# A change to a kernel

A Trainium2 kernel in raw Bass. Each change is traced through the code before it is run; then its result is given, and at the end why.

## The inputs

From the reference program:

~~~python
kernel_name = 'mk_hybrid_d1_jaxref_r4_9bca28'
~~~

The reference program's inputs, by name, type and shape:

~~~text
L0_attn_a_x: float32 [8, 1024, 256]
L0_attn_a_Wq: float32 [256, 256]
L0_attn_a_Wk: float32 [64, 256]
L0_attn_a_Wv: float32 [64, 256]
L0_attn_a_Wo: float32 [256, 256]
L0_attn_a_E: float32 [255, 16]
L0_attn_b_wq: float32 [256, 256]
L0_attn_b_bq: float32 [256]
L0_attn_b_wk: float32 [256, 256]
L0_attn_b_bk: float32 [256]
L0_attn_b_wv: float32 [256, 256]
L0_attn_b_bv: float32 [256]
L0_attn_b_wo: float32 [256, 256]
L0_attn_b_bo: float32 [256]
L0_ffn_w_router: float32 [256, 32]
L0_ffn_w_gate: float32 [32, 256, 256]
L0_ffn_w_up: float32 [32, 256, 256]
L0_ffn_w_down: float32 [32, 256, 256]
~~~

## The kernel

This version passes the check below. Parts that the changes do not touch are left out, as marked.

~~~python
from contextlib import ExitStack
import concourse.bass as bass
from concourse import mybir
F32 = mybir.dt.float32
BF16 = mybir.dt.bfloat16
F32R = mybir.dt.float32r
I32 = mybir.dt.int32
U32 = mybir.dt.uint32
ALU = mybir.AluOpType
ACT = mybir.ActivationFunctionType
AX = mybir.AxisListType
P = 128
B, T, D = 8, 1024, 256
N = B * T
NT = N // P
H, HD = 16, 16
G = 4
HG = H // G
MAX_POS = 128
NREL = 2 * MAX_POS - 1
EPS = 1e-5
E = 32
CAP = 320
CHUNK = 512
# ... lines 25 to 31 stand in the diff
STEPS = 16
BODY = 4
MOVES = 8
def semaphores(nc, names, **rings):
    stack, made = ExitStack(), {}
    for name in names.split():
        made[name] = stack.enter_context(nc.semaphore(name))
    every = list(made.values())
    for name, n in rings.items():
        made[name] = [stack.enter_context(nc.semaphore(f"{name}{k}")) for k in range(n)]
        every += made[name]
    def give_back():
        with nc.Block() as block:
            @block.sync
            def _(sp):
                for handle in every:
                    sp.sem_clear(handle)
        stack.close()
    return made, give_back
def wait(eng, sem, count):
    if not isinstance(count, int) or count > 0:
        eng.wait_ge(sem, count)
def wait_apart(eng, s, sem, count):
    wait(eng, sem, count)
    if not isinstance(count, int):
        eng.sem_inc(s["passed"], 1)
def load_transposed(nc, kind, weights, ident):
    s, give_back = semaphores(nc, "w_read w_turned w_copied")
    with ExitStack() as ctx:
# ... lines 61 to 63 left out
        with nc.Block() as block:
            @block.sync
            def _(sp):
                for k, (w, _, _) in enumerate(weights):
                    rows = min(P, w.shape[0])
                    sp.dma_start(raws[k][0:rows, 0:w.shape[0] // rows, :],
                                 w.rearrange("(a p) d -> p a d", p=rows)).then_inc(s["w_read"], 16)
            @block.tensor
            def _(pe):
                pe.wait_ge(s["w_read"], 16 * len(weights))
                for n, (k, a) in enumerate(jobs):
                    rows = min(P, weights[k][0].shape[0])
                    wait(pe, s["w_copied"], n - 1)
# ... lines 77 to 82 left out
            def _(dve):
                for n, (k, a) in enumerate(jobs):
                    w, out, view = weights[k]
                    rows = min(P, w.shape[0])
# ... lines 87 to 101 left out
        last = nc.vector.bn_stats(stats[:, t, :], xc[:, t, :])
# ... lines 103 to 105 left out
        last = nc.vector.bn_aggr(mv[:, t, :], stats[:, t, :])
# ... lines 107 to 113 left out
        last = nc.vector.tensor_scalar(xn[:, t, :], xc[:, t, :], mv[:, t, 0:1], rstd[:, 2, t:t + 1],
                                       ALU.subtract, ALU.mult)
    last.then_inc(s["xn_ready"], 1)
def project(nc, kind, x_dram, X, w, Q, K, V, ident, clear=None, tail=None):
    A = kind == "A"
# ... lines 119 to 121 left out
    s, give_back = semaphores(nc, "w_in bias_in stat var dev rec xn_ready turned xt_ready mm v_mm q1 qf r1"
                   " v_ready bias_row bias_mm bias_col ones passed scaled combined", x_in=2, parts_out=4, v_out=2)
    with ExitStack() as ctx:
        def sb(name, shape, dt=F32):
            return ctx.enter_context(nc.sbuf_tensor(f"{kind}p_{name}", shape, dt))
        def psum(name, shape):
            return ctx.enter_context(nc.psum_tensor(f"{kind}p_{name}", shape, F32))
# ... lines 129 to 152 left out
        with nc.Block() as block:
# ... lines 154 to 164 left out
            def _(dve):
# ... lines 166 to 178 left out
                rows = nk if A else P
                nc.vector.tensor_copy(bcol[0:rows, 0:2 if A else 4], pT[0:rows, 0, 0:2 if A else 4]).then_inc(s["bias_col"], 1)
            @block.tensor
            def _(pe):
                pe.wait_ge(s["bias_row"], 1)
                rows = nk if A else P
# ... lines 185 to 205 left out
        with nc.Block() as block:
            @block.sync
            def _(sp):
                def load(c, half, b):
                    wait_apart(sp, s, s["xn_ready"], c - 1)
                    sp.dma_start(xin[:, half, :, :],
                                 x_dram[b, half * HALF:(half + 1) * HALF, :]
                                 .rearrange("(t p) d -> p t d", p=P)).then_inc(s["x_in"][half], 16)
                def store(c, half, b):
# ... lines 215 to 219 left out
                    tok = slice(half * HALF, (half + 1) * HALF)
                    for m, (_, rows, _, _) in enumerate(tensors):
# ... lines 222 to 226 left out
                            dst = [K[m - 2, b * 2 + a, :, :, tok] for a in (0, 1)]
                            src = [parts[a * 32:(a + 1) * 32, m, :, :].bitcast(F32) for a in (0, 1)]
                        for o, i_ in zip(dst, src):
                            sp.dma_start(o.rearrange("s p t -> p s t"), i_).then_inc(s["parts_out"][m], 16)
                def clear_rows(c, half, b):
# ... lines 232 to 242 stand in the diff
                    sp.wait_ge(s["v_out"][half], 16 * 2 * B)
            @block.vector
            def _(dve):
                def combine_chunk(c, half, b):
                    _, gate, _, moved, before = tail
                    for t in range(CT):
                        wait_apart(dve, s, moved[half * CT + t], before + 16 * (b + 1))
                    nc.vector.tensor_tensor(yt[:, half, :, :], yt[:, half, :, :], gate[:, bass.ds(c * CT, CT)]
                                            .unsqueeze(2).broadcast_to([P, CT, D]), ALU.mult).then_inc(s["scaled"], 1)
                    wait_apart(dve, s, s["scaled"], c + 1)
                    rows = X[:, bass.ds(c * CT, CT), :]
                    nc.vector.tensor_tensor(rows, rows, yt[:, half, :, :], ALU.add).then_inc(s["combined"], 1)
# ... lines 255 to 263 left out
                def split(c, half, b):
                    dve.wait_ge(s["v_mm"], c + 1)
                    wait(dve, s["v_out"][half], 16 * 2 * b)
# ... lines 267 to 274 left out
                    for m, (prod, rows, scale, col) in enumerate(tensors):
                        dve.wait_ge(s["mm"], len(products) * c + (prod + 1))
                        wait(dve, s["r1"], M * c + (m + 1 - M))
                        nc.vector.tensor_scalar(full[0:rows, m, :], pR[prod][0:rows, :], scale,
                                                0.0 if col is None else bcol[0:rows, col:col + 1],
                                                ALU.mult, ALU.add).then_inc(s["qf"], 1)
                chunks(dve, [(1, norm), (0, split)] + ([] if A else [(2, combine_chunk)]))
            @block.scalar
            def _(act):
# ... lines 284 to 286 left out
                def copy(c, half, b):
                    act.wait_ge(s["turned"], c + 1)
                    wait(act, s["v_mm"], c - 1)
                    nc.scalar.copy(xT[:, half, :, :], pT[:, :, :]).then_inc(s["xt_ready"], 1)
                def first_parts(c, half, b):
                    for m, (prod, rows, scale, col) in enumerate(tensors):
                        act.wait_ge(s["qf"], M * c + (m + 1))
                        wait(act, s["parts_out"][m], (2 * b + half) * (32 if A and m > 1 else 16))
# ... lines 295 to 297 left out
            def _(pool):
                def split(c, half, b):
                    for m, (prod, rows, scale, col) in enumerate(tensors):
                        pool.wait_ge(s["q1"], M * c + (m + 1))
                        nc.gpsimd.tensor_tensor(parts[0:rows, m, 1, :], full[0:rows, m, :],
                                                parts[0:rows, m, 0, :].bitcast(F32), ALU.subtract).then_inc(s["r1"], 1)
                def gather(c, half, b):
                    yd, _, gidx, moved, _ = tail
                    wait(pool, s["combined"], c - 1)
# ... lines 307 to 316 left out
            def _(pe):
                def turn(c, half, b):
                    pe.wait_ge(s["xn_ready"], c + 1)
                    wait(pe, s["xt_ready"], c)
# ... lines 321 to 325 left out
                def multiply(c, half, b):
                    pe.wait_ge(s["xt_ready"], c + 1)
                    wait(pe, s["v_ready"], c)
# ... lines 329 to 333 left out
                    wait(pe, s["qf"], M * c)
                    for k, (wT, at, rows) in enumerate(products):
                        for d in range(2):
                            last = nc.tensor.matmul(pR[k][0:rows, :], wT[:, d, at:at + rows],
# ... lines 338 to 340 left out
    give_back()
WIN = KT
WINDOWS = UNITS * WIN
K2 = 3 * HD
KZ = 62
K2M = KZ + 2
NREL2 = NREL - 1
HEADS = (0, 2, 1, 3)
LEAD_MAX = 13
LEAD_REL = 20
# ... lines 351 to 356 stand in the diff
        for ahead, every, step in stages:
            if 0 <= k + ahead < WINDOWS and (k + ahead) % every == 0:
                step(k + ahead)
def ring_places(A):
# ... lines 361 to 373 stand in the diff
        diff = ctx.enter_context(nc.sbuf_tensor("e_diff", [HD, NREL2], F32))
        parts = ctx.enter_context(nc.sbuf_tensor("e_parts", [HD, 2, NREL2], F32R))
        pt = ctx.enter_context(nc.psum_tensor("e_pt", [P, 2, P], F32))
        with nc.Block() as block:
            @block.sync
# ... lines 379 to 389 stand in the diff
            def _(pe):
                pe.wait_ge(s["e_in"], 32)
                nc.tensor.transpose(pt[0:HD, 0, :], raw[:, 0, :], identF[:, :])
                nc.tensor.transpose(pt[0:HD, 1, 0:NREL - P], raw[0:NREL - P, 1, :],
# ... lines 394 to 399 stand in the diff
                nc.vector.tensor_scalar(diff[:, :], eT[:, 1:NREL], eT[:, 0:1], None, ALU.subtract).then_inc(s["e_diff"], 1)
                dve.wait_ge(s["e_diff"], 1)
                nc.vector.tensor_copy(parts[:, 0, :], diff[:, :]).then_inc(s["e_high"], 1)
                dve.wait_ge(s["e_high"], 1)
                nc.vector.tensor_tensor(parts[:, 1, :], diff[:, :], parts[:, 0, :].bitcast(F32),
                                        ALU.subtract).then_inc(s["e_low"], 1)
    give_back()
def attend(nc, kind, Q, K, V, OV, RD, emb, RR, MD, identF, residual=None):
    A = kind == "A"
# ... lines 409 to 415 stand in the diff
    at_ring = ring_places(A)
    with ExitStack() as ctx:
        def sb(name, shape, dt=F32):
            return ctx.enter_context(nc.sbuf_tensor(f"{kind}a_{name}", shape, dt))
        def psum(name, shape):
            return ctx.enter_context(nc.psum_tensor(f"{kind}a_{name}", shape, F32))
        qs = sb("qs", [P, BODY, 2, HALF], F32R)
        ks = sb("ks", [P, 3, 2, T], F32R)
        vals = sb("vals", [P, 2, KT, NV, VW])
        probs = sb("probs", [P, 2, HG, HALF])
        osb = sb("osb", [P, 2, HALF])
        sums, inv = sb("sums", [P, 2, SUMS]), sb("inv", [P, 2, SUMS])
        bo = sb("bo", [P, D]) if residual else None
        nm = sb("nm", [P, 2, HG * 4])
        ms = sb("ms", [P, 2, HG * 4], F32R)
# ... lines 431 to 438 stand in the diff
        pE = psum("pE", [P, RING, HALF])
        pM = psum("pM", [P, MAXRING, HALF])
        pO = psum("pO", [P, HALF])
        with nc.Block() as block:
            @block.vector
            def _(dve):
                for half in (32, 96):
                    nc.vector.memset(ks[half:half + 32, :, :, :].bitcast(F32), 1.0)
                    nc.vector.memset(qs[half:half + 32, :, :, :].bitcast(F32), 0.0)
        def place(g):
            u, w = divmod(g, WIN)
            return u, w, (u // 4, (u // 2) % 2, u % 2)
        def window(block):
# ... lines 452 to 460 stand in the diff
            @block.sync
            def _(sp):
                def load_queries(g):
                    u, _, (body, jj, qh) = place(g)
                    if u >= BODY:
                        sp.wait_ge(s["pe_full"], at_ring["s", WIN * (u - BODY + 1) - 1, 3] + 1)
                    src = Q.rearrange("i s (d a p) t -> i p s d a t", d=HD, p=2)
                    for p in range(2):
                        for at, part in enumerate((0, 0, 1)):
                            row = 64 * p + at * HD
                            sp.dma_start(qs[row:row + HD, u % BODY, :, :].bitcast(F32),
                                         src[body, p, part, :, 2 * jj:2 * jj + 2, qh * HALF:(qh + 1) * HALF]
                                         ).then_inc(s["qs_in"][u % BODY], 16)
                def load_keys(g):
                    u, _, (body, jj, _) = place(g)
                    if u >= 6:
                        sp.wait_ge(s["pe_full"], at_ring["s", WIN * (u - 4) - 1, 3] + 1)
                    slot = (u // 2) % 3
                    for p in range(2):
                        for at, part in enumerate((0, 1, 0)):
                            row = 64 * p + at * HD
                            if A:
                                src = K.rearrange("v i s (d g) t -> i s g d v t", d=HD)[body, part, jj]
                            else:
                                src = K.rearrange("i s (d a p) t -> i s p d a t", d=HD, p=2)[
                                    body, part, p, :, 2 * jj:2 * jj + 2, :]
                            sp.dma_start(ks[row:row + HD, slot, :, :].bitcast(F32), src).then_inc(s["ks_in"][slot], 16)
                def load_values(g):
                    u, _, (body, jj, _) = place(g)
                    wait(sp, s["probs_used"], WIN * (u - 2))
# ... lines 491 to 504 stand in the diff
                    sp.dma_start(bias[:, g % BIASES, :, :], src).then_inc(s["bias_in"][g % BIASES], 16)
                def store_max(g):
                    u = g // WIN
                    sp.wait_ge(s["pe_free"], at_ring["t", u] + 1)
                    sp.dma_start(MD[u % BODY], mT[:, :].bitcast(F32)).then_inc(s["md_out"], 16)
                def load_max(g):
                    u = g // WIN
                    sp.wait_ge(s["md_out"], 16 * (u + 1))
                    src = MD.rearrange("b (s a p r) q -> b p s a r q", s=2, a=2, p=2)
                    for p in range(2):
                        row = 64 * p + KZ
                        sp.dma_start(qs[row:row + 2, u % BODY, :, :].bitcast(F32).rearrange("s a (r q) -> s a r q", q=P),
                                     src[u % BODY, p]).then_inc(s["m_in"][u % BODY], 16)
# ... lines 518 to 521 left out
                def load_sums(g):
                    body = g // (BODY * WIN)
                    for k in range(2):
                        sp.wait_ge(s["od_out"][k], 16 * BODY // 2 * (body + 1))
# ... lines 526 to 532 left out
                if residual:
                    sp.dma_start(bo[:, :], residual[1].rearrange("(a n) -> a n", a=1)
                                 .broadcast_to([P, D])).then_inc(s["bias_row"], 16)
# ... lines 536 to 541 left out
                sp.wait_ge(s["rd_out"], 16 * UNITS // BODY)
            @block.tensor
            def _(pe):
                def scores(n):
                    def step(g):
                        u, w, (_, _, qh) = place(g)
                        h, row = HEADS[n], 64 * (HEADS[n] % 2)
                        if w == 0 and n == 0:
                            pe.wait_ge(s["m_in"][u % BODY], 32 * (u // BODY + 1))
                        wait(pe, s["pe_free"], at_ring["s", g, n] - RING + 1)
                        out = pE[:, at_ring["s", g, n] % RING, :]
                        keys = ks[row:row + K2M, (u // 2) % 3]
                        if not A:
                            nc.tensor.matmul(out, keys[:, h // 2, w * P:(w + 1) * P], qs[row:row + K2M, u % BODY, h // 2, :],
                                             start=True, stop=True).then_inc(s["pe_full"], 1)
                            return
                        left = [b for b in range(4) if 4 * qh + b >= w + 2]
                        right = [b for b in range(4) if 4 * qh + b <= w - 2]
                        for v, blocks in ((0, left), (1, right)):
                            if blocks:
                                cols = slice(blocks[0] * P, (blocks[-1] + 1) * P)
                                last = nc.tensor.matmul(out[:, cols], keys[:, v, w * P:(w + 1) * P],
                                                        qs[row:row + K2M, u % BODY, h // 2, cols], start=True, stop=True)
                        if len(left) + len(right) == 4:
                            last.then_inc(s["pe_full"], 1)
                    return step
                def near_scores(n):
                    def step(g):
                        u, w, (_, _, qh) = place(g)
                        blocks = [b for b in range(4) if abs(w - 4 * qh - b) <= 1]
                        if w == 0 and n == 0:
                            pe.wait_ge(s["band_ready"], 2 * (u + 1))
                        for b in blocks:
                            r = w - 4 * qh - b
                            last = nc.tensor.transpose(pE[:, at_ring["s", g, n] % RING, b * P:(b + 1) * P],
                                                       near[:, u % BANDS, HEADS[n], b, (r + 1) * P:(r + 2) * P], identF[:, :])
                        if blocks:
                            last.then_inc(s["pe_full"], 1)
                    return step
                def maximum(odd, half):
                    def step(g):
                        u, w, (_, _, qh) = place(g)
                        h, qb, row = 2 * (w // 4) + odd, w % 4, 64 * odd
                        bank = 2 * reduced(u, h, qb) // PARTS - 2 + half
                        out = pM[:, bank % MAXRING, :]
                        if w == 0 and odd and half == 0:
                            pe.wait_ge(s["qs_in"][u % BODY], 96 * (u // BODY + 1))
                            if u % 2 == 0:
                                pe.wait_ge(s["ks_in"][(u // 2) % 3], 96 * (u // 6 + 1))
                        if A:
                            wait(pe, s["max_free"], bank - MAXRING + 1)
                        elif half == 0:
                            wait(pe, s["max_free"], (bank - MAXRING) // 2 + 1)
                        query = qs[row:row + KZ, u % BODY, h // 2, qb * P:(qb + 1) * P]
                        keys = ks[row:row + KZ, (u // 2) % 3]
                        if not A:
                            last = nc.tensor.matmul(out, query, keys[:, h // 2, half * HALF:(half + 1) * HALF],
                                                    start=True, stop=True)
                        else:
                            q = 4 * qh + qb
                            runs, col = [], 0
                            for v, first, n in ((1, q + 2, KT - q - 2), (0, 0, min(q + 2, KT))):
                                while n > 0:
                                    m = min(n, 4 - col % 4)
                                    runs.append((col, v, first, m))
                                    col, first, n = col + m, first + m, n - m
                            for c, v, first, m in runs:
                                if c // 4 == half:
                                    last = nc.tensor.matmul(out[:, (c % 4) * P:(c % 4 + m) * P], query,
                                                            keys[:, v, first * P:(first + m) * P], start=True, stop=True)
                        if A or half == 1:
                            last.then_inc(s["max_full"], 1)
# ... lines 614 to 628 stand in the diff
                        if u % 2 == 0:
                            pe.wait_ge(s["v_in"][jj], 16 * (u // 4 + 1))
                        wait(pe, s["ot_copied"], u)
                    pe.wait_ge(s["pe_free"], at_ring["s", g, 3] + 1)
                    for h in range(HG):
                        last = nc.tensor.matmul(pO[h * VW:(h + 1) * VW, :], vals[:, jj, w, 0 if A else h, :],
                                                probs[:, g % 2, h, :], start=(w == 0), stop=(w == WIN - 1),
                                                tile_position=(0, h * VW))
                    last.then_inc(s["probs_used"], 1)
                def turn_max(g):
                    u = g // WIN
                    pe.wait_ge(s["ms_ready"], u + 1)
                    wait(pe, s["pe_free"], at_ring["t", u] - RING + 1)
# ... lines 642 to 653 stand in the diff
                def maximum(g):
                    u, w, (_, _, qh) = place(g)
                    if A and w == 0:
                        wait(dve, s["band_ready"], 2 * (u - 1))
                        if u >= BANDS:
                            dve.wait_ge(s["pe_full"], at_ring["s", WIN * (u - BANDS + 1) - 1, 3] + 1)
                    qb = w % 4
                    for odd in (1, 0):
                        h = 2 * (w // 4) + odd
                        at = h * 4 + qb
                        bank = 2 * reduced(u, h, qb) // PARTS - 2
                        first, second = (pM[:, (bank + half) % MAXRING, :] for half in range(2))
                        if not A:
                            both = pM[:, bank % MAXRING:bank % MAXRING + 2, :].rearrange("p a k -> p (a k)")
                            dve.wait_ge(s["max_full"], reduced(u, h, qb))
                            nc.vector.reduce_max(nm[:, u % 2, at:at + 1], both, AX.X, negate=True).then_inc(s["max_free"], 1)
                            continue
                        dve.wait_ge(s["max_full"], reduced(u, h, qb) - 1)
                        nc.vector.reduce_max(mpart[:, u % 2, at, 0:1], first, AX.X).then_inc(s["max_free"], 1)
                        dve.wait_ge(s["max_full"], reduced(u, h, qb))
                        blocks = window(4 * qh + qb)
# ... lines 675 to 683 stand in the diff
                        dve.wait_ge(s["max_free"], 2 * PARTS * (g + 1))
                        if A:
                            of = slice(2 * (w - 3), 2 * (w + 1))
                            nc.vector.reduce_max(nm[:, u % 2, of], mpart[:, u % 2, of, :], AX.X,
                                                 negate=True).then_inc(s["nm_ready"], 1)
                    if w == WIN - 1:
                        if A:
                            dve.wait_ge(s["nm_ready"], 2 * (u + 1))
                        if u > 0:
                            dve.wait_ge(s["pe_free"], at_ring["t", u - 1] + 1)
                        nc.vector.tensor_copy(ms[:, 0, :], nm[:, u % 2, :]).then_inc(s["ms_hi"], 1)
                        dve.wait_ge(s["ms_hi"], u + 1)
                        nc.vector.tensor_tensor(ms[:, 1, :], nm[:, u % 2, :], ms[:, 0, :].bitcast(F32),
                                                ALU.subtract).then_inc(s["ms_ready"], 1)
                def invert(g):
                    body = g // (BODY * WIN)
                    dve.wait_ge(s["sums_in"], 16 * (body + 1))
                    wait(dve, s["rd_out"], 16 * (body - 1))
                    nc.vector.reciprocal(inv[:, body % 2, :], sums[:, body % 2, :]).then_inc(s["inverted"], 1)
                windows([(LEAD_MAX, 1, maximum), (-BODY * WIN - 9, BODY * WIN, invert)])
# ... lines 704 to 712 stand in the diff
                    pool.wait_ge(s["nm_ready"], 2 * u + two + 1)
                    edge, lo = (0, P) if qh == 0 else (3, 0)
                    rest = slice(1, 4) if qh == 0 else slice(0, 3)
                    for h in (2 * two, 2 * two + 1):
                        m = nm[:, u % 2, h * 4:(h + 1) * 4]
                        one = near[:, u % BANDS, h, edge, lo:lo + 2 * P]
                        nc.gpsimd.tensor_tensor(one, one, m[:, edge:edge + 1].broadcast_to([P, 2 * P]), ALU.add)
                        three = near[:, u % BANDS, h, rest, :]
                        last = nc.gpsimd.tensor_tensor(three, three, m[:, rest].unsqueeze(2).broadcast_to([P, 3, 3 * P]), ALU.add)
                    last.then_inc(s["band_ready"], 1)
                if residual:
                    pool.wait_ge(s["bias_row"], 16)
                    for t in range(0, NT, CT):
# ... lines 726 to 732 stand in the diff
                    def step(g):
                        act.wait_ge(s["pe_full"], at_ring["s", g, n] + 1)
                        if n == 0:
                            wait(act, s["probs_used"], g - 1)
                        nc.scalar.activation(probs[:, g % 2, HEADS[n], :], pE[:, at_ring["s", g, n] % RING, :],
                                             ACT.Exp).then_inc(s["pe_free"], 1)
# ... lines 739 to 747 stand in the diff
                    act.wait_ge(s["pe_full"], at_ring["t", u] + 1)
                    wait(act, s["md_out"], 16 * u)
                    nc.scalar.copy(mT[:, :], pE[0:2 * HG * 4, at_ring["t", u] % RING, 0:P]).then_inc(s["pe_free"], 1)
                def copy_out(g):
                    u = g // WIN
# ... lines 753 to 762 stand in the diff
        for ahead, step in stages:
            if 0 <= k + ahead < 2 * B:
                step(k + ahead)
def after_attention(nc, kind, x_dram, X, OV, RD, w, identF, BUF, gate, gidx, sent, before):
    A = kind == "A"
    BN = 4
    s, give_back = semaphores(
        nc, "w_in divided wo_mm added stats aggr var dev rec shifts xn_ready moved_on turned xt_ready"
        " routed shifted mask iota set choosing ranking oh cum ranked row placed weighed",
        o_in=BN, d_in=BN, x_in=2)
    with ExitStack() as ctx:
        def sb(name, shape, dt=F32):
            return ctx.enter_context(nc.sbuf_tensor(f"{kind}o_{name}", shape, dt))
        def psum(name, shape):
            return ctx.enter_context(nc.psum_tensor(f"{kind}o_{name}", shape, F32))
# ... lines 778 to 806 left out
        with nc.Block() as block:
# ... lines 808 to 827 left out
            def _(dve):
# ... lines 829 to 840 left out
                def add(c):
# ... lines 842 to 901 left out
            def _(pool):
                def place(c):
                    first, rank, row, past, last_row = choice[:, c % 2, 0, :], choice[:, c % 2, 1, :], *(
# ... lines 905 to 908 left out
                    nc.gpsimd.tensor_scalar(row, first, float(CAP), float(E * CAP - 1), ALU.mult, ALU.add).then_inc(s["row"], 1)
                    pool.wait_ge(s["row"], 4 * c + 1)
                    nc.gpsimd.tensor_tensor(row, row, rank, ALU.add)
                    nc.gpsimd.tensor_scalar(past, gate[:, here], -65536.0, 65536.0, ALU.mult, ALU.add).then_inc(s["row"], 1)
                    pool.wait_ge(s["row"], 4 * c + 2)
                    nc.gpsimd.tensor_tensor(row, row, past, ALU.add).then_inc(s["row"], 1)
                    pool.wait_ge(s["row"], 4 * c + 3)
                    nc.gpsimd.tensor_scalar(last_row, row, float(E * CAP - 1), None, ALU.min).then_inc(s["row"], 1)
# ... lines 917 to 930 left out
                nc.gpsimd.affine_select(out=upper[:, :], in_=upper[:, :], compare_op=ALU.is_ge, fill=0.0,
                                        base=0, pattern=[[1, P]], channel_multiplier=-1).then_inc(s["mask"], 1)
# ... lines 933 to 936 left out
            def _(act):
# ... lines 938 to 940 left out
                def normalize(c):
                    r = rstd[:, c % 2]
                    act.wait_ge(s["shifts"], c + 1)
                    for t in range(CT):
                        if c >= BN:
                            act.wait_ge(sent[c % BN * CT + t], before + 16 * (c // BN))
                        last = nc.scalar.activation(xn[:, c % BN, t, :], X[:, c * CT + t, :], ACT.Identity,
                                                    bias=r[:, 3, t:t + 1], scale=r[:, 2, t:t + 1])
# ... lines 949 to 953 left out
                def add_normalized(c):
                    r = rstd[:, c % 2]
                    for t in range(CT):
                        last = nc.scalar.activation(X[:, c * CT + t, :], X[:, c * CT + t, :], ACT.Identity,
                                                    bias=r[:, 3, t:t + 1], scale=r[:, 4, t:t + 1])
# ... lines 959 to 1003 left out
def experts(nc, name, w, BUF, YD, identF):
    R = 4
# ... lines 1006 to 1009 left out
    s, give_back = semaphores(nc, "x_turned xt_ready gu_mm silu hidden down_mm y_ready passed", in_x=R, in_w=R, y_out=2)
    with ExitStack() as ctx:
        def sb(label, shape, dt=F32):
            return ctx.enter_context(nc.sbuf_tensor(f"{name}_{label}", shape, dt))
# ... lines 1014 to 1019 left out
        def psum(label, shape):
            return ctx.enter_context(nc.psum_tensor(f"{name}_{label}", shape, F32))
# ... lines 1022 to 1036 left out
        with nc.Block() as block:
# ... lines 1038 to 1094 left out
            def _(act):
                def copy(e, slot, body):
                    act.wait_ge(s["x_turned"], e + 1)
                    wait(act, s["gu_mm"], 2 * (e - 1))
                    nc.scalar.copy(xT[:, slot % 2, :, :], pT[:, :, 0:CAP]).then_inc(s["xt_ready"], 1)
# ... lines 1100 to 1105 left out
            def _(dve):
# ... lines 1107 to 1112 left out
                def copy(e, slot, body):
                    dve.wait_ge(s["down_mm"], e + 1)
                    wait(dve, s["y_out"][slot % 2], 32 * (2 * body + slot // 2))
                    nc.vector.tensor_copy(y[:, slot % 2, 0:FULL, :], pY[:, 0:FULL, :])
                    nc.vector.tensor_copy(y[0:LASTR, slot % 2, FULL, :], pY[0:LASTR, FULL, :]).then_inc(s["y_ready"], 1)
                expert_loop(dve, [(0, multiply), (-1, copy)])
    give_back()
def combine(nc, X, YD, gate, gidx, out, moved, before):
    R = MOVES
    s, give_back = semaphores(nc, "combined", out_sent=4)
    with ExitStack() as ctx:
        yt = ctx.enter_context(nc.sbuf_tensor("final_yt", [P, R, D], F32))
        with nc.Block() as block:
# ... lines 1126 to 1140 left out
            def _(sp):
                rows = out.rearrange("b (t p) d -> p (b t) d", p=P)
# ... lines 1143 to 1149 left out
def block_kernel(nc, x, a_wq, a_wk, a_wv, a_wo, emb, b_wq, b_bq, b_wk, b_bk, b_wv, b_bv, b_wo, b_bo,
# ... lines 1151 to 1158 left out
    RR = nc.dram_tensor("relative_rows", (2, STEPS, P, RELROW), F32).ap()
    MD = nc.dram_tensor("maxima", (BODY, 2 * HG * 4, P), F32).ap()
    BUF = nc.dram_tensor("expert_in", (E * CAP, D), F32).ap()
    YD = nc.dram_tensor("expert_out", (E * CAP, D), F32).ap()
    with ExitStack() as ctx:
        def sb(name, shape, dt=F32):
            return ctx.enter_context(nc.sbuf_tensor(name, shape, dt))
        identF = sb("identF", [P, P])
        gate, gidx = sb("gate", [P, NT]), sb("gidx", [P, NT], U32)
        s, give_back = semaphores(nc, "id_zero id_one")
        once = ExitStack()
        zeros = once.enter_context(nc.sbuf_tensor("zeros", [P, CAP * E * D // P // (2 * B)], F32))
        clearing, clearing_done = semaphores(nc, "zeroed")
        with nc.Block() as block:
            @block.gpsimd
            def _(pool):
                nc.gpsimd.memset(identF[:, :], 0.0).then_inc(s["id_zero"], 1)
                pool.wait_ge(s["id_zero"], 1)
                nc.gpsimd.affine_select(out=identF[:, :], in_=identF[:, :], compare_op=ALU.not_equal,
                                        fill=1.0, base=0, pattern=[[-1, P]],
                                        channel_multiplier=1).then_inc(s["id_one"], 1)
# ... lines 1180 to 1192 left out
        X = sb("X", [P, NT, D])
        moved = [ctx.enter_context(nc.semaphore(f"moved{k}")) for k in range(MOVES)]
        sent = [ctx.enter_context(nc.semaphore(f"sent{k}")) for k in range(2 * MOVES)]
        for kind, w, before in (("A", wa, 0), ("B", wb, 16 * (NT // (2 * MOVES)))):
            if kind == "B":
                project(nc, "B", None, X, wb, Q, KB, VB, identF,
                        tail=(YD, gate, gidx, moved, 0))
# ... lines 1200 to 1224 left out
~~~

## The check

Each version is built for the chip and then run in the instruction-level simulator with its race detector on. The run must end, and the outputs must be finite and agree with the reference within bounds. A version can fail by a data race, a semaphore race, a deadlock, NaN or inf, wrong values, a read of memory that it has not written, or a refusal by the build. The simulator fills memory that was never written with NaN and refuses most reads of bytes that still belong to an earlier tile.

## Change 1, to the kernel above

~~~diff
--- before.py
+++ after.py
@@ -25,7 +25,6 @@
 CT = CHUNK // P
 KT = T // P
 VW = 2 * HD
-REL = NREL - 1 + P
 RELROW = 512
 UNITS = B * G * 2
 HALF = T // 2
@@ -232,11 +231,12 @@
                     zeros, zeroed, buf, rel_rows = clear
                     rows = buf.rearrange("(b h p r) d -> b h p (r d)", b=B, h=2, p=P)
                     sp.dma_start(rows[b, half], zeros[:, 0:rows.shape[3]]).then_inc(zeroed, 16)
-                    left = rel_rows.rearrange("a (b s) p c -> a b p s c", b=B)[half, b, :, :, 0:P + 1]
-                    sp.dma_start(left, zeros[:, 0:2 * (P + 1)].rearrange("p (s c) -> p s c", s=2)).then_inc(zeroed, 16)
+                    rows = rel_rows.rearrange("a (b s) p c -> a b p s c", b=B)[half, b]
+                    for edge in (slice(0, P + 1), slice(P + NREL, RELROW)):
+                        sp.dma_start(rows[:, :, edge], zeros[:, 0:2 * (P + 1)].rearrange("p (s c) -> p s c", s=2)).then_inc(zeroed, 16)
                 chunks(sp, ([(2, load)] if A else []) + [(0, store)] + ([(0, clear_rows)] if clear else []))
                 if clear:
-                    sp.wait_ge(clear[1], 2 * 16 * 2 * B)
+                    sp.wait_ge(clear[1], 3 * 16 * 2 * B)
                 for m in range(M):
                     sp.wait_ge(s["parts_out"][m], 16 * 2 * B * (2 if A and m > 1 else 1))
                 for half in range(2):
@@ -351,6 +351,8 @@
 LEAD_TURN = 5
 BANDS = 3
 BIASES = 8
+RELS = 6
+LEAD_TAIL = 16
 SUMS = 2 * 2 * HG * HALF // P
 def windows(stages):
     for k in range(-3 * WIN - 1, WINDOWS + 2 * WIN):
@@ -361,13 +363,13 @@
     found = {}
     def put(*what):
         found[what] = len(found)
-    windows(([(LEAD_REL, 1, lambda g: put("r", g))] if A else [])
-            + [(0, 1, lambda g: put("s", g, 0)), (0, 1, lambda g: put("s", g, 1)),
-               (0, 1, lambda g: put("s", g, 2)), (0, 1, lambda g: put("s", g, 3)),
-               (LEAD_TURN, WIN, lambda g: put("t", g // WIN))])
+    windows([(0, 1, lambda g: put("s", g, 0)), (0, 1, lambda g: put("s", g, 1)),
+             (0, 1, lambda g: put("s", g, 2)), (0, 1, lambda g: put("s", g, 3))]
+            + ([(LEAD_REL, 1, lambda g: put("r", g))] if A else [])
+            + [(LEAD_TURN, WIN, lambda g: put("t", g // WIN))])
     return found
 def relative_parts(nc, emb, rel, identF):
-    s, give_back = semaphores(nc, "e_in e_turned e_copied e_diff e_high e_low e_placed")
+    s, give_back = semaphores(nc, "e_in e_cleared e_turned e_copied e_diff e_high e_low e_placed")
     with ExitStack() as ctx:
         raw = ctx.enter_context(nc.sbuf_tensor("e_raw", [P, 2, HD], F32))
         eT = ctx.enter_context(nc.sbuf_tensor("e_T", [HD, 2 * P], F32))
@@ -379,11 +381,12 @@
             def _(sp):
                 sp.dma_start(raw[:, 0, :], emb[0:P, :]).then_inc(s["e_in"], 16)
                 sp.dma_start(raw[0:NREL - P, 1, :], emb[P:NREL, :]).then_inc(s["e_in"], 16)
+                sp.wait_ge(s["e_cleared"], 1)
                 sp.wait_ge(s["e_low"], 1)
                 for p in range(2):
                     for at, part in enumerate((0, 1, 0)):
                         row = 64 * p + at * HD
-                        sp.dma_start(rel[row:row + HD, :].bitcast(F32),
+                        sp.dma_start(rel[row:row + HD, p, :].bitcast(F32),
                                      parts[:, part, :].bitcast(F32)).then_inc(s["e_placed"], 16)
                 sp.wait_ge(s["e_placed"], 16 * 6)
             @block.tensor
@@ -394,6 +397,7 @@
                                     identF[0:NREL - P, 0:NREL - P]).then_inc(s["e_turned"], 1)
             @block.vector
             def _(dve):
+                nc.vector.memset(rel[:, :, :].bitcast(F32), 0.0).then_inc(s["e_cleared"], 1)
                 dve.wait_ge(s["e_turned"], 1)
                 nc.vector.tensor_copy(eT[:, 0:NREL], pt[0:HD, :, :].rearrange("p a b -> p (a b)")[:, 0:NREL]).then_inc(s["e_copied"], 1)
                 dve.wait_ge(s["e_copied"], 1)
@@ -409,7 +413,7 @@
     names = "pe_full pe_free max_full max_free nm_ready ms_hi ms_ready md_out probs_used ot_copied sums_in inverted rd_out bias_row"
     rings = dict(qs_in=BODY, m_in=BODY, ks_in=3, v_in=2, od_out=2)
     if A:
-        names, rings = names + " far_max tail_ready band_ready", dict(rings, rel_out=4, bias_in=BIASES)
+        names, rings = names + " far_max beyond_set tail_ready band_ready", dict(rings, rel_out=RELS, bias_in=BIASES)
     s, give_back = semaphores(nc, names, **rings)
     NV = 1 if A else HG
     RING, MAXRING, PARTS = (4, 3, 2) if A else (3, 4, 1)
@@ -431,8 +435,9 @@
         mT = sb("mT", [2 * HG * 4, P], F32R)
         if A:
             mpart = sb("mpart", [P, 2, HG * 4, 3])
-            rel = sb("rel", [P, NREL2], F32R)
-            relsb = sb("relsb", [P, 4, 2, REL])
+            rel = sb("rel", [P, 2, NREL2], F32R)
+            relsb = sb("relsb", [P, RELS, 2, NREL2])
+            beyond = sb("beyond", [P, P])
             bias = sb("bias", [P, BIASES, 2, 3 * P])
             near = sb("near", [P, BANDS, HG, 4, 3 * P])
             relative_parts(nc, emb, rel, identF)
@@ -452,9 +457,9 @@
             return [r for r in (-1, 0, 1) if 0 <= block + r < KT]
         def of_relative(g):
             u, j = divmod(g, WIN)
-            return u, 2 * (j // 4) + 1 - j % 2, 2 * ((j % 4) // 2)
+            return u, 2 * (j // 4), j % 4
         def relative_of(u, h, qb):
-            return WIN * u + 4 * (h // 2) + 2 * (qb // 2) + 1 - h % 2
+            return WIN * u + 4 * (h // 2) + qb
         def reduced(u, h, qb):
             return PARTS * (2 * (WIN * u + 4 * (h // 2) + qb) + 2 - h % 2)
         with nc.Block() as block:
@@ -491,14 +496,13 @@
                     sp.dma_start(vals[:, jj, :, :, :].rearrange("p k h c -> p (k h c)"),
                                  V[body, :, jj, :, :].rearrange("p k c -> p (k c)")).then_inc(s["v_in"][jj], 16)
                 def store_relative(g):
-                    sp.wait_ge(s["tail_ready"], g + 1)
-                    sp.dma_start(RR[(g // WIN) % 2, 2 * (g % WIN):2 * (g % WIN) + 2, :, P + 1:P + 1 + REL]
-                                 .rearrange("q p c -> p q c"), relsb[:, g % 4, :, :]).then_inc(s["rel_out"][g % 4], 16)
+                    sp.wait_ge(s["pe_free"], at_ring["r", g] + 1)
+                    sp.dma_start(RR[(g // WIN) % 2, 2 * (g % WIN):2 * (g % WIN) + 2, :, P + 1:P + NREL]
+                                 .rearrange("q p c -> p q c"), relsb[:, g % RELS, :, :]).then_inc(s["rel_out"][g % RELS], 16)
                 def load_relative(g):
-                    sp.wait_ge(s["rel_out"][g % 4], 16 * (g // 4 + 1))
+                    sp.wait_ge(s["rel_out"][g % RELS], 16 * (g // RELS + 1))
                     if g >= BIASES:
-                        u, h, qb = of_relative(g - BIASES)
-                        sp.wait_ge(s["max_free"], reduced(u, h, qb + 1))
+                        sp.wait_ge(s["max_free"], reduced(*of_relative(g - BIASES)))
                     base = RR[(g // WIN) % 2, 2 * (g % WIN):2 * (g % WIN) + 2, :, :]
                     src = bass.AP(tensor=base.tensor, offset=base.offset + P - 1,
                                   ap=[[RELROW - 1, P], [P * RELROW, 2], [1, 3 * P]])
@@ -614,15 +618,12 @@
                     return step
                 def relative(g):
                     u, h, qb = of_relative(g)
-                    row = 64 * (h % 2)
                     if g % WIN == 0:
                         pe.wait_ge(s["qs_in"][u % BODY], 96 * (u // BODY + 1))
                     wait(pe, s["pe_free"], at_ring["r", g] - RING + 1)
-                    for k in range(2):
-                        last = nc.tensor.matmul(pE[:, at_ring["r", g] % RING, k * NREL2:(k + 1) * NREL2],
-                                                qs[row:row + K2, u % BODY, h // 2, (qb + k) * P:(qb + k + 1) * P],
-                                                rel[row:row + K2, :], start=True, stop=True)
-                    last.then_inc(s["pe_full"], 1)
+                    nc.tensor.matmul(pE[:, at_ring["r", g] % RING, 0:2 * NREL2],
+                                     qs[:, u % BODY, h // 2, qb * P:(qb + 1) * P],
+                                     rel[:, :, :].rearrange("p k c -> p (k c)"), start=True, stop=True).then_inc(s["pe_full"], 1)
                 def weigh(g):
                     u, w, (_, jj, _) = place(g)
                     if w == 0:
@@ -642,12 +643,11 @@
                     nc.tensor.matmul(pE[0:2 * HG * 4, at_ring["t", u] % RING, 0:P],
                                      ms[:, :, :].rearrange("p s r -> p (s r)").bitcast(F32),
                                      identF[:, :], start=True, stop=True).then_inc(s["pe_full"], 1)
-                windows(([(LEAD_REL, 1, relative)] if A else [])
-                        + [(0, 1, scores(0)), (LEAD_MAX, 1, maximum(1, 0)), (0, 1, scores(1)), (LEAD_MAX, 1, maximum(1, 1))]
+                windows([(0, 1, scores(0)), (LEAD_MAX, 1, maximum(1, 0)), (0, 1, scores(1)), (LEAD_MAX, 1, maximum(1, 1))]
                         + ([(0, 1, near_scores(0)), (0, 1, near_scores(1))] if A else [])
                         + ([(-1, 1, weigh)] if A else [])
                         + [(0, 1, scores(2)), (LEAD_MAX, 1, maximum(0, 0)), (0, 1, scores(3)), (LEAD_MAX, 1, maximum(0, 1))]
-                        + ([(0, 1, near_scores(2)), (0, 1, near_scores(3))] if A else [(-1, 1, weigh)])
+                        + ([(0, 1, near_scores(2)), (0, 1, near_scores(3)), (LEAD_REL, 1, relative)] if A else [(-1, 1, weigh)])
                         + [(LEAD_TURN, WIN, turn_max)])
             @block.vector
             def _(dve):
@@ -675,9 +675,9 @@
                         far, lo = (KT - len(blocks)) * P - HALF, (blocks[0] + 1) * P
                         r = relative_of(u, h, qb)
                         nc.vector.reduce_max(mpart[:, u % 2, at, 1:2], second[:, 0:far], AX.X)
-                        dve.wait_ge(s["bias_in"][r % BIASES], 16 * (r // BIASES + 1))
+                        dve.wait_ge(s["tail_ready"], r + 1)
                         nc.vector.tensor_tensor_reduce(out=near[:, u % BANDS, h, qb, lo:lo + len(blocks) * P],
-                                                       in0=second[:, far:HALF], in1=bias[:, r % BIASES, qb % 2, lo:lo + len(blocks) * P],
+                                                       in0=second[:, far:HALF], in1=bias[:, r % BIASES, h % 2, lo:lo + len(blocks) * P],
                                                        scale=1.0, scalar=-3.0e38, op0=ALU.add, op1=ALU.max,
                                                        accum_out=mpart[:, u % 2, at, 2:3]).then_inc(s["max_free"], 1)
                     if w % 4 == 3:
@@ -704,9 +704,12 @@
             @block.gpsimd
             def _(pool):
                 def tail(g):
-                    pool.wait_ge(s["pe_free"], at_ring["r", g] + 1)
-                    nc.gpsimd.tensor_copy(relsb[:, g % 4, :, NREL2:REL],
-                                          relsb[:, g % 4, :, NREL2 - 1:NREL2].broadcast_to([P, 2, P])).then_inc(s["tail_ready"], 1)
+                    pool.wait_ge(s["bias_in"][g % BIASES], 16 * (g // BIASES + 1))
+                    for k in range(2):
+                        part = bias[:, g % BIASES, k, 2 * P:3 * P]
+                        last = nc.gpsimd.scalar_tensor_tensor(out=part, in0=beyond[:, :], scalar=relsb[:, g % RELS, k, NREL2 - 1:NREL2],
+                                                              in1=part, op0=ALU.mult, op1=ALU.add)
+                    last.then_inc(s["tail_ready"], 1)
                 def band(g):
                     u, w, (_, _, qh) = place(g)
                     two = w // 4
@@ -726,7 +729,12 @@
                         rows = residual[0][:, t:t + CT, :]
                         nc.gpsimd.tensor_tensor(rows, rows, bo[:, :].unsqueeze(1).broadcast_to([P, CT, D]), ALU.add)
                 if A:
-                    windows([(LEAD_REL, 1, tail), (LEAD_MAX - 3, 4, band)])
+                    nc.gpsimd.memset(beyond[:, :], 1.0).then_inc(s["beyond_set"], 1)
+                    pool.wait_ge(s["beyond_set"], 1)
+                    nc.gpsimd.affine_select(out=beyond[:, :], in_=beyond[:, :], compare_op=ALU.is_ge, fill=0.0,
+                                            base=0, pattern=[[1, P]], channel_multiplier=-1).then_inc(s["beyond_set"], 1)
+                    pool.wait_ge(s["beyond_set"], 2)
+                    windows([(LEAD_TAIL, 1, tail), (LEAD_MAX - 3, 4, band)])
             @block.scalar
             def _(act):
                 def exp(n):
@@ -739,9 +747,10 @@
                     return step
                 def copy_relative(g):
                     act.wait_ge(s["pe_full"], at_ring["r", g] + 1)
-                    if g >= 4:
-                        act.wait_ge(s["rel_out"][g % 4], 16 * (g // 4))
-                    nc.scalar.copy(relsb[:, g % 4, :, 0:NREL2], pE[:, at_ring["r", g] % RING, 0:2 * NREL2]
+                    if g >= RELS:
+                        act.wait_ge(s["rel_out"][g % RELS], 16 * (g // RELS))
+                        act.wait_ge(s["tail_ready"], g - RELS + 1)
+                    nc.scalar.copy(relsb[:, g % RELS, :, :], pE[:, at_ring["r", g] % RING, 0:2 * NREL2]
                                    .rearrange("p (q c) -> p q c", q=2)).then_inc(s["pe_free"], 1)
                 def copy_max(g):
                     u = g // WIN
@@ -753,10 +762,10 @@
                     act.wait_ge(s["probs_used"], WIN * (u + 1))
                     wait(act, s["od_out"][u % 2], 16 * (u // 2))
                     nc.scalar.copy(osb[:, u % 2, :], pO[:, :]).then_inc(s["ot_copied"], 1)
-                windows(([(LEAD_REL, 1, copy_relative)] if A else [])
-                        + [(0, 1, exp(0))] + ([] if A else [(-WIN - 1, WIN, copy_out)]) + [(0, 1, exp(1))]
+                windows([(0, 1, exp(0))] + ([] if A else [(-WIN - 1, WIN, copy_out)]) + [(0, 1, exp(1))]
                         + ([(-WIN, WIN, copy_out)] if A else [])
-                        + [(0, 1, exp(2)), (0, 1, exp(3)), (LEAD_TURN, WIN, copy_max)])
+                        + [(0, 1, exp(2)), (0, 1, exp(3))] + ([(LEAD_REL, 1, copy_relative)] if A else [])
+                        + [(LEAD_TURN, WIN, copy_max)])
     give_back()
 def in_steps(*stages):
     for k in range(-4, 2 * B + 4):
~~~

### Trace

1. Hunks in order.
- `REL` is removed.
- `clear_rows` clears two edges of `RR` rows, and the final `zeroed` wait becomes 3*16*2*B.
- `RELS = 6` and `LEAD_TAIL = 16` are new.
- `ring_places` puts "r" after the four "s" places.
- `relative_parts` gains `e_cleared`, a memset of `rel`, and placement into `rel[row, p, :]`.
- `attend` gains `beyond_set`, six `rel_out` semaphores, `rel` [P,2,254], `relsb` [P,6,2,254] and `beyond` [P,P].
- `of_relative` and `relative_of` now pair two heads for one query block.
- `store_relative` and `load_relative` get new waits, slots and columns.
- PE `relative` becomes one matmul, issued late in the window.
- DVE `maximum` waits on `tail_ready` and indexes `bias` by `h % 2`.
- Pool `tail` now edits `bias`, and Pool builds `beyond`.
- ACT `copy_relative` moves after exp(3) and gains a `tail_ready` wait.

2. Clearing. Does every byte that the skewed load reads get written? NREL = 255, so the edges are 0:129 and 383:512, each 129 wide. The source is 2*129 = 258 of the 1280 columns of `zeros`. The store covers `P + 1:P + NREL` = 129:383, 254 columns. The load starts at 127-p+c with c up to 383, so columns 0 to 510. All are written. Three DMAs of 16 over 16 chunks give 768, which is the wait. `(b s)` is 8*2 = 16 steps and `a` is the half, so all of `RR` is covered.

3. `rel`. Could a placement DMA meet the memset? SP runs `wait_ge(s["e_cleared"], 1)` before any placement, so the two are ordered. Rows 0..47 of plane 0 and rows 64..111 of plane 1 hold parts; everything else is 0.

4. The matmul now reads all 128 rows of `qs`.
- Rows 0..47 and 64..111 come from `load_queries`.
- Rows 48..61 and 112..125 keep the memset 0.0.
- Rows 62, 63, 126 and 127 are written by `load_max`. Their values are finite and meet zeros in `rel`.
- Is there a race on them? relative(8u..8u+7) runs at k = 8u-20..8u-13. load_max(u) waits `md_out`, which follows copy_max, which follows turn_max(u) on PE at k = 8u-5. Per the Trainium skill's TensorE page, matmuls complete in program order, so the read is earlier.
- The previous writer, load_max(u-4), was awaited through `m_in` at k = 8u-32.
- Both directions are ordered. For u < 4 the rows hold the memset value.

5. Matmul shape. The output is 508 fp32 = 2032 bytes in one 2 KiB bank. `rel` flattens contiguously, and both operands are F32R. Plane k is the head parity, `qs[:, u % BODY, h // 2, ...]` has even heads at row 0 and odd heads at row 64, so column k*254+c belongs to head h+k.

6. Ring order. PE increments `pe_full` as s0, s1, s2, s3, r, t. Windows with near blocks shift the increments to near_scores, which comes before `relative` and keeps this order. ACT frees in the order exp0..exp3, copy_relative, copy_max, and `ring_places` agrees. In steady state s(k,3) waits on the place four back, r(k+19), copied at the end of ACT's window k-1, or on t after a turn window. Both are earlier.

7. Indices. maximum(g) has w = 4*(h//2)+qb, so `relative_of` gives r = g. For g = 13 (u=1, j=5), `of_relative` gives h = 2, qb = 1; heads 3 and 2 read planes 1 and 0. `reduced` for even h is 4g+4, the last `max_free` increment of maximum(g). load_relative(g) therefore overwrites slot g%8 only after all of maximum(g-8). For g = 8 it waits for 4, which is all of maximum(0).

8. Tail values. Column 127-p+c ≥ 383 means c-256 ≥ p. `affine_select` with pattern +1 and multiplier -1 keeps 1 where j-p ≥ 0, which is the same set. There the loaded value is 0, and 1*last+0 equals the old repeated column. Where j < p, 0*last adds nothing. The memset, select and first use are separated by `beyond_set` waits 1 and 2.

9. `relsb` lifetime. Pool's read of slot g%6 follows the ACT copy by the chain pe_free, store, rel_out, load, bias_in. Reuse at g ≥ 6 waits `rel_out` ≥ 16*(g//6) and `tail_ready` ≥ g-5. For g = 6 these are 16 and 1, which are store 0 and tail 0. Store g+6 cannot start before load g has landed, so a `rel_out` wait is not met by a foreign increment.

10. `RR` reuse. Store g+16 follows copy(g+16), which waited for tail g+10, hence tail g, hence bias_in for load g. Ordered.

11. `bias`. DMA, then Pool in place on columns 256:384, then `tail_ready`, then DVE. The two Pool operations touch different k; each core finishes the first before the second, so the increment on `last` covers both. DVE lost its direct `bias_in` wait, but `tail_ready` carries it.

12. Deadlock. copy_relative(k+20) needs tail(k+14), from Pool window k-2. maximum(k+13) needs tail(k+13), from window k-3. band in window k' needs nm_ready from DVE window k', which needs only earlier tails. near_scores at k = 8u needs band(8u+4) from Pool window 8u-6. No cycle appears among PE, ACT, DVE and Pool. SP's stage list (lines 536 to 541) is left out. A load lead from 15 up to the store's, with the store's at most 20 and the store first where the two are equal, suffices; at 14 with the store first, copy(6), tail(0) and load(0) could close a loop. Whether that holds cannot be read.

13. Legality and space. `gpsimd.scalar_tensor_tensor` has SBUF operands, all starting at partition 0, with an fp32 [P,1] scalar. The Trainium skill does not say whether Pool accepts this form, so some risk of refusal stays. SBUF grows by 1016+512-32 = 1496 bytes. The listed attend-A tensors and outer small ones total about 184 KB, against about 208 KiB usable. If `X` (64 KiB) were live too, the earlier version would not have fitted either. PSUM is unchanged.

14. Weighing. No printed line yields a fault. The riskiest new access is the full-height read of `qs` with its maximum rows, closed by `sp.wait_ge(s["md_out"], 16 * (u + 1))` and the zeroed `rel`. Next is the in-place Pool edit of `bias`, closed by `dve.wait_ge(s["tail_ready"], r + 1)`. What remains is the unseen SP order and the Pool instruction's acceptance. The forecast is a pass.

Verdict before the run: it passes the check (chance of passing: 80 in 100).

### Result

The version was refused by the build.

~~~text
ValueError: I-27812: Engine Pool is invalid for TensorScalarPtr instruction. Must be DVE. A scalar_tensor_tensor runs only on the Vector engine (DVE), and the compiler refuses the program. Use nc.vector.scalar_tensor_tensor
  line 704, in attend: @block.gpsimd
  line 737, in _: windows([(LEAD_TAIL, 1, tail), (LEAD_MAX - 3, 4, band)])
  line 361, in windows: step(k + ahead)
  line 710, in tail: last = nc.gpsimd.scalar_tensor_tensor(out=part, in0=beyond[:, :], scalar=relsb[:, g % RELS, k, NREL2 - 1:NREL2],
~~~

## Trying a fix

The message refuses `nc.gpsimd.scalar_tensor_tensor` in `tail` (line 710), reached from the Pool call of `windows` (737) through `step(k + ahead)` (361). Step 13 raised acceptance only as a risk. The change's new body of `tail` set it off: it multiplies and adds in one `scalar_tensor_tensor`, and that form belongs to DVE. The repair must form the same `beyond * last + part` on Pool, keeping its place in the semaphore chain. Two `tensor_tensor` instructions do so, with the column broadcast as `band` broadcasts `m`. The product needs a buffer, `spread`, a wait between its write and the add, and a wait before the next write. Moving the work to DVE would disturb the order of `maximum`. No other printed Pool line uses this form.

~~~diff
--- before.py
+++ after.py
@@ -414,5 +414,5 @@
     rings = dict(qs_in=BODY, m_in=BODY, ks_in=3, v_in=2, od_out=2)
     if A:
-        names, rings = names + " far_max beyond_set tail_ready band_ready", dict(rings, rel_out=RELS, bias_in=BIASES)
+        names, rings = names + " far_max beyond_set tail_spread tail_ready band_ready", dict(rings, rel_out=RELS, bias_in=BIASES)
     s, give_back = semaphores(nc, names, **rings)
     NV = 1 if A else HG
@@ -439,4 +439,5 @@
             relsb = sb("relsb", [P, RELS, 2, NREL2])
             beyond = sb("beyond", [P, P])
+            spread = sb("spread", [P, 2, P])
             bias = sb("bias", [P, BIASES, 2, 3 * P])
             near = sb("near", [P, BANDS, HG, 4, 3 * P])
@@ -706,9 +707,11 @@
                 def tail(g):
                     pool.wait_ge(s["bias_in"][g % BIASES], 16 * (g // BIASES + 1))
-                    for k in range(2):
-                        part = bias[:, g % BIASES, k, 2 * P:3 * P]
-                        last = nc.gpsimd.scalar_tensor_tensor(out=part, in0=beyond[:, :], scalar=relsb[:, g % RELS, k, NREL2 - 1:NREL2],
-                                                              in1=part, op0=ALU.mult, op1=ALU.add)
-                    last.then_inc(s["tail_ready"], 1)
+                    wait(pool, s["tail_ready"], g)
+                    nc.gpsimd.tensor_tensor(spread[:, :, :], beyond[:, :].unsqueeze(1).broadcast_to([P, 2, P]),
+                                            relsb[:, g % RELS, :, NREL2 - 1:NREL2].broadcast_to([P, 2, P]),
+                                            ALU.mult).then_inc(s["tail_spread"], 1)
+                    pool.wait_ge(s["tail_spread"], g + 1)
+                    part = bias[:, g % BIASES, :, 2 * P:3 * P]
+                    nc.gpsimd.tensor_tensor(part, part, spread[:, :, :], ALU.add).then_inc(s["tail_ready"], 1)
                 def band(g):
                     u, w, (_, _, qh) = place(g)
~~~

Pool already runs `tensor_tensor` with broadcast operands of both shapes used here, so the refusal should go. `tail_spread` reaches g + 1 before the add, and `tail_ready` at g frees `spread`; both waits are met by earlier Pool work, so they close no loop. `tail_ready` still rises once per `tail`. One semaphore and 1,024 bytes per partition are added to about 184 KB. The order of the left-out SP stages is the main remaining risk, since the build never reached the run. Chance of passing: 82 in 100.

The patched version passed the check.

The run confirms the split in two `nc.gpsimd.tensor_tensor` calls, and that the refusal hid no second fault; nothing was run on a chip. The patch cures the fault for the check and gives up only the fused form, for one more buffer and semaphore. Neither the wait on `tail_spread` nor the one on `tail_ready` was tested alone. That moving the work to DVE would disturb `maximum` was not tried. The printed code shows no other place to mend.

## Why change 1 failed

The rule comes from the build's message: a `scalar_tensor_tensor` runs on the Vector engine and is refused on Pool. The refusal falls while `tail` is traced, before anything is simulated, and its message names the engine and the instruction alone; memory, partitions and waits do not enter into it.

Before the change the Pool block issued no such call. Its `tail` was a plain `nc.gpsimd.tensor_copy` of the broadcast last column into `relsb`.

On a chip. The build refuses this version, so no program exists and nothing reaches a chip.

The trace in hindsight. Step 13 went wrong. It reached the right instruction and named a risk of refusal, after it had listed SBUF operands, starts at partition 0 and an fp32 [P,1] scalar. Those facts concern memory and shape; which engine may run the opcode was left open. Step 14's "No printed line yields a fault" was false. It ranked the `qs` read and the in-place `bias` edit as the riskiest accesses and left the instruction's acceptance among what remains. The verdict then gave 80 for a pass.

The printed code offered a warning short of proof. Every other printed Pool arithmetic call is `tensor_tensor`, `tensor_scalar` or `tensor_copy`, so the change introduced a kind of call with no printed precedent on that engine; some Pool lines are left out. The Trainium skill's VectorE page names `scalar_tensor_tensor` among that engine's instructions.

The figures of steps 2, 5, 7 and 13 hold on a recount: 768 for `zeroed`, 2032 bytes in the bank, 4g+4 for `reduced`, 1496 bytes of growth. The SP order that steps 12 and 14 left open caused no deadlock in the run of the patched version.

To carry over. When a change puts a kind of instruction on an engine that the kernel has not used there, check first whether that engine may run it. A `scalar_tensor_tensor` is refused on Pool, however legal its operands and ordering are.
